# A change to a kernel

A Trainium2 kernel in raw Bass for eight cores. Each change is traced through the code before it is run; then its result is given, and at the end why.

## The kernel

This version passes the check below. Parts that the changes do not touch are left out, as marked.

~~~python
import os
from contextlib import ExitStack
import numpy as np
import ml_dtypes
import concourse.bass as bass
import concourse.mybir as mybir
from concourse.bass_utils import run_bass_kernel_spmd
F32 = mybir.dt.float32
BF16 = mybir.dt.bfloat16
F8 = mybir.dt.float8e4
AF = mybir.ActivationFunctionType
ALU = mybir.AluOpType
AX = mybir.AxisListType
H = 16
HD = 64
D = 1024
FF = 4096
P = 128
# ... lines 19 to 21 left out
NT = 32
LN_EPS = 1e-5
XSA_EPS = 1e-8
# ... lines 25 to 38 left out
def _consts():
    bf = ml_dtypes.bfloat16
    blk = np.zeros((P, P), dtype=np.float32)
# ... lines 42 to 54 left out
    def wait_ge(self, sem, val):
        if val <= 0 or self.met.get(sem.name, 0) >= val:
            return
        self.met[sem.name] = val
        self.e.wait_ge(sem, val)
class Turns:
    def __init__(self):
        self.at = {}
        self.used = 0
    def fill(self, key):
        self.at[key] = len(self.at)
        return self.at[key]
    def take(self, key):
        n = self.at[key]
        assert n == self.used, (key, n, self.used)
        self.used += 1
        return n
# ... lines 72 to 86 left out
    B, S, Dm = x.shape
# ... lines 88 to 106 left out
def emit_all(nc, stack):
    K = Ctx()
    S = Sems()
    K.S = S
    K.stack = stack
    K.nc = nc
    K.pe, K.ve, K.se = Eng(nc.tensor), Eng(nc.vector), Eng(nc.scalar)
    K.sp, K.gp = Eng(nc.sync), Eng(nc.gpsimd)
    K.T0, K.T1 = Turns(), Turns()
    K.x_in = nc.dram_tensor("x_in", [2, 2048, D], F32, kind="ExternalInput")
    K.x_out = nc.dram_tensor("x_out", [2, 2048, D], F32, kind="ExternalOutput")
    K.W = {k: nc.dram_tensor(k, dev_shape(k, s), F32, kind="ExternalInput")
# ... lines 119 to 123 left out
    K.s_xn0 = nc.dram_tensor("s_xn0", [NT, P, D], BF16)
    K.s_of = nc.dram_tensor("s_of", [NT, P, D], BF16)
    K.s_xn1 = nc.dram_tensor("s_xn1", [NT, P, D], BF16)
    K.s_q1 = nc.dram_tensor("s_q1", [NT, P, D], BF16)
    K.s_x1 = nc.dram_tensor("s_x1", [NT, P, D], F32)
    K.s_x2 = nc.dram_tensor("s_x2", [NT, P, D], F32)
    K.s_w1t = [nc.dram_tensor(f"s_w1t{i}", [32, P, D], F8) for i in (0, 1)]
    K.s_w2t = [nc.dram_tensor(f"s_w2t{i}", [32, P, D], F8) for i in (0, 1)]
    K.s_wT = {k: nc.dram_tensor("s_" + k + "T", [8, P, D], BF16) for k in ATTN1}
    K.ps = stack.enter_context(nc.psum_tensor("ps", [P, 4096], F32))
    def sb(name, shape, dt):
        return stack.enter_context(nc.sbuf_tensor(name, shape, dt))
    def sem(name):
        return stack.enter_context(nc.semaphore(name))
    K.ident = sb("ident", [P, P], BF16)
    K.mask = sb("mask", [P, P], BF16)
    K.blk = sb("blk", [P, P], BF16)
    K.ones = sb("ones", [P, P], F32)
    K.onesb = sb("onesb", [P, 64], BF16)
    K.epsc = sb("epsc", [P, 1], F32)
    K.nbg = sb("nbg", [P, 8], F32)
    K.b1c0 = sb("b1c0", [P, 32], F32)
    K.sums = sb("sums", [P, 64], F32)
    K.psum2 = sb("psum2", [P, 2], F32)
    K.ws = [sb(f"ws{i}", [P, 2], F32) for i in (0, 1)]
    K.th = sb("th", [P, 2], F32)
    K.thn = sb("thn", [P, 2], F32)
    K.s1all = sb("s1all", [P, NT], F32)
    S.c_ld = sem("c_ld")
    S.ph = sem("ph")
    S.t0, S.t0e = sem("t0_full"), sem("t0_free")
    S.t1, S.t1e = sem("t1_full"), sem("t1_free")
    S.wl = [sem(f"wn_ld{i}") for i in range(3)]
    S.stg = [sem(f"stage_st{i}") for i in range(2)]
    S.p_abs = sem("prep_abs")
    S.p_sum = sem("prep_sum")
    S.p_tern = sem("prep_tern")
    K.phase = 0
    K.wl_val = {}
    K.wl_cnt = [0, 0, 0]
    K.stg_base = [0, 0]
    with nc.allow_non_contiguous_dma(reason="one-time small bias loads"):
        sp = nc.sync
        sp.dma_start(K.ident[:], cd["c_ident"].ap()).then_inc(S.c_ld, 16)
        sp.dma_start(K.mask[:], cd["c_mask"].ap()).then_inc(S.c_ld, 16)
        sp.dma_start(K.blk[:], cd["c_blk"].ap()).then_inc(S.c_ld, 16)
        sp.dma_start(K.ones[:], cd["c_ones"].ap()).then_inc(S.c_ld, 16)
        sp.dma_start(K.onesb[:], cd["c_onesb"].ap()).then_inc(S.c_ld, 16)
        sp.dma_start(K.nbg[:], K.W["L0_attn_bg"].ap().rearrange(
            "(i p) -> p i", p=P)).then_inc(S.c_ld, 16)
        sp.dma_start(K.b1c0[:], K.W["L0_ffn_b1"].ap().rearrange(
            "(i p) -> p i", p=P)).then_inc(S.c_ld, 16)
    K.n_c = 7 * 16
    S.c_rdy = sem("c_rdy")
    K.ve.wait_ge(S.c_ld, K.n_c)
    nc.vector.memset(K.epsc[:], LN_EPS)
    nc.vector.drain()
    nc.vector.tensor_scalar_mul(K.nbg[:], K.nbg[:], -1.0)
    nc.vector.drain().then_inc(S.c_rdy, 1)
    for q in (K.pe, K.se):
        q.wait_ge(S.c_rdy, 1)
    phase1(K)
# ... lines 186 to 194 stand in the diff
    S = K.S
    K.nc.tensor.drain().then_inc(S.ph, 1)
    K.nc.vector.drain().then_inc(S.ph, 1)
    K.nc.scalar.drain().then_inc(S.ph, 1)
    K.nc.gpsimd.drain().then_inc(S.ph, 1)
    K.nc.sync.drain().then_inc(S.ph, 1)
    for q in (K.pe, K.ve, K.se, K.sp, K.gp):
        q.wait_ge(S.ph, 5 * K.phase)
def bank(K, b, n=1):
    return K.ps[:, b * 512:(b + n) * 512]
def t16(K, b, dt):
    return K.ps[:, b * 512:(b + 1) * 512].bitcast(dt)
def spread_row(K, dst, row, n, b0, loaded, done):
    K.pe.wait_ge(loaded, 16)
    for i in range(n // 512):
        mm = K.nc.tensor.matmul(bank(K, b0 + i), K.ones[0:1, :], row[:, i * 512:(i + 1) * 512],
                                start=True, stop=True)
    mm.then_inc(done, 1)
    K.ve.wait_ge(done, 1)
    K.nc.vector.tensor_copy(dst, bank(K, b0, n // 512))
def by_tile(ap, t):
    return ap.rearrange("p (t j c) -> p t j c", t=t, j=8)
def prep_buffers(K, sk, tag, nw):
    nc = K.nc
    K.nw = nw
    K.wn = [sk.enter_context(nc.sbuf_tensor(f"wn{tag}{i}", [P, D], F32)) for i in range(nw)]
    K.below = [sk.enter_context(nc.sbuf_tensor(f"below{tag}{i}", [P, D], BF16)) for i in (0, 1)]
    K.tern = [sk.enter_context(nc.sbuf_tensor(f"tern{tag}{i}", [P, D], F8)) for i in (0, 1)]
def prep_load_wn(K, L, n):
    gp, S = K.gp, K.S
# ... lines 225 to 228 left out
    elif m >= 0:
        gp.wait_ge(S.p_abs, 64 * L + m + 1)
    w = K.W[f"L{L}_ffn_W1" if n % 64 < 32 else f"L{L}_ffn_W2"]
    K.nc.gpsimd.dma_start(K.wn[s][:], w.ap()[n % 32]).then_inc(S.wl[s], 16)
    K.wl_val[(L, n)] = (s, K.wl_cnt[s] + 16)
    K.wl_cnt[s] += 16
def prep_abs(K, L, n):
    s, v = K.wl_val[(L, n)]
    K.se.wait_ge(K.S.wl[s], v)
    K.nc.scalar.activation(K.wn[s][:], K.wn[s][:], AF.Abs,
                           accum_out=K.sums[:, n:n + 1]).then_inc(K.S.p_abs, 1)
def prep_scale_pe(K, L):
    n = K.T0.fill(("scale", L))
    K.pe.wait_ge(K.S.t0e, n)
    K.pe.wait_ge(K.S.p_sum, L + 1)
    K.nc.tensor.matmul(K.ps[:, 6 * 512:6 * 512 + 2], K.ones[:], K.psum2[:],
                       start=True, stop=True).then_inc(K.S.t0, 1)
def prep_scale_ve(K, L):
    ve, S, v = K.ve, K.S, K.nc.vector
# ... lines 248 to 252 left out
    ve.wait_ge(S.t0, n + 1)
    v.tensor_scalar(K.ws[L][:], K.ps[:, 6 * 512:6 * 512 + 2], 1.0 / (FF * D),
                    1e-8 if L == 0 else 1e-5, ALU.mult, ALU.max).then_inc(S.t0e, 1)
# ... lines 256 to 260 left out
    ve, S, v = K.ve, K.S, K.nc.vector
# ... lines 262 to 269 left out
def prep_store(K, L, m):
    gp, S = K.gp, K.S
    gp.wait_ge(S.p_tern, 64 * L + m + 1)
    dst = K.s_w1t[L].ap()[m] if m < 32 else K.s_w2t[L].ap()[m - 32]
    K.nc.gpsimd.dma_start(dst, K.tern[m % 2][:]).then_inc(S.stg[m % 2], 16)
PREP1 = (0, 2, 4, 6, 8, 11, 12, 15)
def phase1(K):
    S, nc = K.S, K.nc
    with ExitStack() as sk:
        def sb(name, shape, dt):
            return sk.enter_context(nc.sbuf_tensor(name, shape, dt))
        def sem(name):
            return K.stack.enter_context(nc.semaphore(name))
        K.wproj = [sb("w" + c, [P, 8 * D], BF16) for c in "gvkq"]
        K.xt = [sb(f"xt{i}", [P, 2 * D], F32) for i in (0, 1)]
        K.xtok = [sb(f"xtok{i}", [P, D], BF16) for i in (0, 1)]
        K.xnb = [sb(f"xnb{i}", [P, 2 * D], BF16) for i in (0, 1)]
        K.kfm = [sb(f"kfm{i}", [P, 2 * D], BF16) for i in (0, 1)]
        K.qfm = [sb(f"qfm{i}", [P, 2 * D], BF16) for i in (0, 1)]
        K.vtok = [sb(f"vtok{i}", [P, 2 * D], BF16) for i in (0, 1)]
        K.ktok = [sb(f"ktok{i}", [P, 2 * D], BF16) for i in (0, 1)]
        K.G2 = [sb(f"G2{i}", [P, 2 * D], BF16) for i in (0, 1)]
        K.F = sb("F", [P, 2 * D], BF16)
        K.vtfm = sb("vtfm", [P, 2 * D], BF16)
        K.spg = [sb(f"spg{i}", [P, 512], F32) for i in (0, 1)]
        K.cs = [sb(f"cs{i}", [P, 513], F32) for i in (0, 1)]
        K.sm = [sb(f"sm{i}", [P, 4], F32) for i in (0, 1)]
        K.Tb = [sb(f"Tb{i}", [P, 16], F32) for i in (0, 1)]
        K.ees = sb("ees", [P, 16], F32)
        K.EE = [sb(f"EE{i}", [P, 16], F32) for i in (0, 1)]
        K.At = [sb(f"At{i}", [P, D], BF16) for i in (0, 1)]
        K.Wst = sb("Wst", [P, D], BF16)
        K.WT = sb("WT", [P, D], BF16)
        K.of = [sb(f"of{i}", [P, D], BF16) for i in (0, 1)]
        K.bn = sb("bn", [P, 24], F32)
        K.mv = sb("mv", [P, 4], F32)
        K.rl = sb("rl", [P, 2], F32)
        K.rstd = sb("rstd", [P, 2], F32)
        K.nb = sb("nb", [P, 2], F32)
        prep_buffers(K, sk, "a", 3)
        S.x_ld = [sem(f"x_ld{i}") for i in (0, 1)]
        S.xn_st = [sem(f"xn_st{i}") for i in (0, 1)]
        S.of_st = [sem(f"of_st{i}") for i in (0, 1)]
        S.wp_ld = [sem(f"wp_ld{i}") for i in range(4)]
        S.p_grp, S.a_h, S.v_h = sem("proj_done"), sem("proj_act"), sem("proj_ve")
        S.a_sp, S.v_cc, S.a_f = sem("softplus"), sem("gate_cc"), sem("gate_f")
        S.v_ee, S.a_ee = sem("ee_sum"), sem("ee_exp")
        S.v_st, S.a_rs, S.v_nb, S.a_xn = (sem("ln_stats"), sem("ln_rstd"),
                                          sem("ln_nb"), sem("ln_xn"))
        S.p_s, S.v_s = sem("score_done"), sem("score_mask")
        S.p_o, S.v_o = sem("out_done"), sem("out_gate")
        S.p_p, S.v_w = sem("state_done"), sem("state_decay")
        K.pcnt = {}
# ... lines 323 to 328 left out
        K.pcnt[(NB, 0)] = n
# ... lines 330 to 334 left out
        K.stg_base = [512, 512]
# ... lines 336 to 347 left out
def p1_pe(K):
    pe, S, t = K.pe, K.S, K.nc.tensor
    for it in range(-1, NB + 1):
        for g in range(16):
            if 0 <= it < NB:
# ... lines 353 to 356 left out
                xb = by_tile(K.xnb[it % 2], 2)
# ... lines 358 to 396 left out
    pe, S, t = K.pe, K.S, K.nc.tensor
# ... lines 398 to 421 left out
        at = K.At[oh % 2]
# ... lines 423 to 456 left out
        ps = t16(K, 6, BF16)
# ... lines 458 to 461 left out
    S, g = K.S, K.nc.gpsimd
# ... lines 463 to 474 left out
    se, S, a = K.se, K.S, K.nc.scalar
# ... lines 476 to 543 left out
    ve, S, v = K.ve, K.S, K.nc.vector
# ... lines 545 to 592 left out
    ve, S, v = K.ve, K.S, K.nc.vector
    sp, cs, sm, T = K.spg[g % 2], K.cs[g % 2], K.sm[g % 2], K.Tb[it % 2]
# ... lines 595 to 612 left out
    ve, S, v = K.ve, K.S, K.nc.vector
# ... lines 614 to 650 left out
    sp, S, s = K.sp, K.S, K.nc.sync
# ... lines 652 to 676 left out
def phase2(K):
    S, nc = K.S, K.nc
    with ExitStack() as sk:
        def sb(name, shape, dt):
            return sk.enter_context(nc.sbuf_tensor(name, shape, dt))
        def sem(name):
            return K.stack.enter_context(nc.semaphore(name))
        K.w1f = sb("w1f", [P, 32 * D], F8)
        K.w2f = sb("w2f", [P, 32 * D], F8)
        K.wo = sb("wo", [P, 8 * D], BF16)
        K.xnB = [sb(f"xnB{i}", [P, 4 * D], BF16) for i in (0, 1)]
        K.ofB = sb("ofB", [P, 4 * D], BF16)
        K.hT = sb("hT", [P, 32 * 512], BF16)
        K.xr = [sb(f"xr{i}", [P, D], F32) for i in range(4)]
        K.xc = sb("xc", [P, D], F32)
        K.qh = sb("qh", [P, D], BF16)
        K.xn1 = sb("xn1", [P, D], BF16)
        K.qst = [sb(f"qst{i}", [P, D], BF16) for i in (0, 1)]
        K.xst = [sb(f"xst{i}", [P, D], BF16) for i in (0, 1)]
        K.b2bc = sb("b2bc", [P, D], F32)
        K.b2row = sb("b2row", [1, D], F32)
        K.bn2 = sb("bn2", [P, 48], F32)
        K.mv2 = sb("mv2", [P, 8], F32)
        K.std = sb("std", [P, 4], F32)
        K.rs2 = sb("rs2", [P, 4], F32)
        K.qm = sb("qm", [P, 4], F32)
        prep_buffers(K, sk, "b", 2)
        S.w2_ld = [sem(f"w2_ld{i}") for i in range(8)]
        S.wo_ld = sem("wo_ld")
        S.b2_ld = sem("b2_ld")
        S.w1_ld = [sem(f"w1_ld{i}") for i in range(8)]
# ... lines 708 to 731 left out
def p2_pe(K):
    pe, S, t = K.pe, K.S, K.nc.tensor
    for n in range(NF + 1):
# ... lines 735 to 770 left out
        for tt in range(4):
            u = 4 * n + tt
            b0 = 2 + 2 * (u % 2)
# ... lines 774 to 809 left out
def p2_se(K):
    se, S, a = K.se, K.S, K.nc.scalar
    for n in range(NF + 1):
        for ft in range(32):
            h = 32 * n + ft
            if n < NF:
                se.wait_ge(S.p_f1, h + 1)
                se.wait_ge(S.p_f2, 4 * n)
                a.activation(K.hT[:, ft * 512:(ft + 1) * 512], bank(K, h % 2), AF.Gelu,
                             bias=K.b1c0[:, ft:ft + 1]).then_inc(S.a_g, 1)
# ... lines 820 to 823 left out
            if n >= 1 and ft >= 5 and ft < 26:
                tl = 4 * (n - 1) + (ft + 1) // 6 - 1
                if ft % 6 == 5:
# ... lines 827 to 829 left out
                    a.activation(K.xn1[:], K.xc[:], AF.Identity,
                                 scale=K.rs2[:, tl % 4:tl % 4 + 1]).then_inc(S.a_x1, 1)
# ... lines 832 to 838 left out
def p2_ve(K):
    ve, S, v = K.ve, K.S, K.nc.vector
    mv = K.mv2.ap().rearrange("p (t s) -> p t s", t=4)
    for n in range(NF + 1):
        for ft in range(32):
# ... lines 844 to 847 left out
            if n >= 1 and ft % 6 == 4 and ft < 24:
# ... lines 849 to 865 left out
                if tl >= 1:
                    ve.wait_ge(S.t0, K.T0.at[("q", tl - 1)] + 1)
# ... lines 868 to 872 left out
            if n >= 1 and ft >= 6 and ft % 6 == 0 and ft < 26:
                tl = 4 * (n - 1) + ft // 6 - 1
                k = K.T0.take(("q", tl))
                ve.wait_ge(S.t0, k + 1)
                ve.wait_ge(S.q_st[tl % 2], 16 * (tl // 2))
                v.tensor_copy(K.qst[tl % 2][:], t16(K, 6, BF16)).then_inc(S.t0e, 1)
            if n < NF and ft >= 28:
                tt = ft - 28
                ve.wait_ge(S.xr_ld[tt], 16 * (n + 1))
# ... lines 882 to 890 left out
        for tt in range(4):
# ... lines 892 to 894 left out
            v.tensor_tensor(K.xr[tt][:], K.xr[tt][:], bank(K, 2 + 2 * (u % 2), 2),
                            ALU.add).then_inc(S.v_acc, 1)
            v.drain()
            for q in (0, 1):
                v.bn_stats(K.bn2[:, tt * 12 + q * 6:tt * 12 + (q + 1) * 6],
                           K.xr[tt][:, q * 512:(q + 1) * 512])
            v.drain()
            v.bn_aggr(mv[:, tt, :], K.bn2[:, tt * 12:(tt + 1) * 12])
        v.drain().then_inc(S.v_mv, 1)
def p2_sp(K):
    sp, S, s = K.sp, K.S, K.nc.sync
    x = K.x_in.ap().rearrange("b (t p) d -> (b t) p d", p=P)
    def load_w(dst, src, q, done):
        s.dma_start(dst[:, q * 4 * D:(q + 1) * 4 * D].rearrange("p (t c) -> p t c", t=4),
                    src.ap()[4 * q:4 * q + 4].rearrange("t p c -> p t c")).then_inc(done[q], 16)
# ... lines 910 to 913 left out
    s.dma_start(K.b2row[:], K.W["L0_ffn_b2"].ap().rearrange("(o f) -> o f", o=1)).then_inc(S.b2_ld, 16)
    load_xb(0)
    for q in range(8):
        load_w(K.w1f, K.s_w1t[0], q, S.w1_ld)
    for n in range(NF + 1):
        for ft in range(32):
            h = 32 * n + ft
            if n == 0 and ft % 4 == 0:
                load_w(K.w2f, K.s_w2t[0], ft // 4, S.w2_ld)
# ... lines 923 to 928 left out
            if n < NF and ft in (6, 12, 18, 24):
                tt = ft // 6 - 1
                sp.wait_ge(S.v_q, 4 * (n - 1) + tt + 1)
                sp.wait_ge(S.x1_st[tt], 16 * n)
                s.dma_start(K.xr[tt][:], x[4 * n + tt]).then_inc(S.xr_ld[tt], 16)
            if n >= 1 and ft >= 7 and ft < 27 and ft % 6 in (1, 2):
                tl = 4 * (n - 1) + ft // 6 - 1
                if ft % 6 == 1:
                    sp.wait_ge(S.t0e, K.T0.at[("q", tl)] + 1)
                    s.dma_start(K.s_q1.ap()[tl], K.qst[tl % 2][:]).then_inc(S.q_st[tl % 2], 16)
                else:
                    sp.wait_ge(S.t1e, K.T1.at[("x1", tl)] + 1)
                    s.dma_start(K.s_xn1.ap()[tl], K.xst[tl % 2][:]).then_inc(S.xs_st[tl % 2], 16)
        if n == NF:
            break
        for tt in range(4):
            u = 4 * n + tt
            sp.wait_ge(S.v_acc, u + 1)
            s.dma_start(K.s_x1.ap()[u], K.xr[tt][:]).then_inc(S.x1_st[tt], 16)
    for i in range(4):
        sp.wait_ge(S.x1_st[i], 16 * NF)
# ... lines 950 to 1302 stand in the diff
        def sb(name, shape, dt):
            return sk.enter_context(nc.sbuf_tensor(name, shape, dt))
        def sem(name):
            return K.stack.enter_context(nc.semaphore(name))
        K.u1 = sb("u1", [P, 32 * D], F8)
        K.u2 = sb("u2", [P, 32 * D], F8)
        K.q1 = [sb(f"q1{i}", [P, D], BF16) for i in range(3)]
        K.x2 = [sb(f"x2{i}", [P, D], F32) for i in range(3)]
        K.h4 = [sb(f"h4{i}", [P, FF], BF16) for i in (0, 1)]
# ... lines 1312 to 1339 left out
def p4_pe(K):
    pe, S, t = K.pe, K.S, K.nc.tensor
    w1 = K.u1.ap().rearrange("p (i j r) -> p i j r", i=32, j=8)
    for it in range(NT + 1):
        for fc in range(8):
            n = 8 * it + fc
            if it < NT:
# ... lines 1347 to 1349 left out
                for j in range(8):
                    mm = t.matmul(bank(K, n % 2).rearrange("p (a b) -> p a b", a=4),
# ... lines 1352 to 1354 left out
            if it >= 1 and fc % 2 == 1:
# ... lines 1356 to 1358 left out
                if q % 2 == 0:
                    k = K.T0.fill(("h", it - 1, q))
                    pe.wait_ge(S.t0e, k)
                    ps = t16(K, 6, BF16)
                else:
                    k = K.T1.fill(("h", it - 1, q))
                    pe.wait_ge(S.t1e, k)
                    ps = t16(K, 7, BF16)
# ... lines 1367 to 1369 left out
                mm.then_inc(S.t0 if q % 2 == 0 else S.t1, 1)
        if it >= 1:
            u = it - 1
            pe.wait_ge(S.v_o4, u - 1)
            b0 = 2 + 2 * (u % 2)
            for ft in range(32):
                q = ft // 8
                pe.wait_ge(S.t1e if q % 2 else S.t0e,
# ... lines 1378 to 1384 left out
def p4_se(K):
    se, S, a = K.se, K.S, K.nc.scalar
# ... lines 1387 to 1402 left out
def p4_ve(K):
# ... lines 1404 to 1406 left out
    for it in range(NT + 1):
# ... lines 1408 to 1425 left out
        if it < NT:
# ... lines 1427 to 1437 left out
            for q in range(4):
                cols = slice(q * D, (q + 1) * D)
# ... lines 1440 to 1443 left out
        if it >= 1:
            u = it - 1
            ve.wait_ge(S.p_o4, u + 1)
            b0 = 2 + 2 * (u % 2)
            v.scalar_tensor_tensor(K.x2[u % 3][:], bank(K, b0, 2), K.s2[u % 2][:],
                                   K.x2[u % 3][:], ALU.mult, ALU.add).then_inc(S.v_o4, 1)
def p4_ve_max(K, it, fc):
    K.ve.wait_ge(K.S.a_g4, 8 * it + fc + 1)
    K.nc.vector.tensor_reduce(K.mx[:, fc:fc + 1], K.h4[it % 2][:, fc * 512:(fc + 1) * 512],
                              axis=AX.X, op=ALU.max, apply_absolute_value=True)
# ... lines 1454 to 1483 left out
~~~

## The check

Each version is built for the chip and then run in the instruction-level simulator with its race detector on. The run must end, and the outputs must be finite and agree with the reference within bounds. A version can fail by a data race, a semaphore race, a deadlock, NaN or inf, wrong values, a read of memory that it has not written, or a refusal by the build. The simulator fills memory that was never written with NaN and refuses most reads of bytes that still belong to an earlier tile.

## Change 1, to the kernel above

~~~diff
--- before.py
+++ after.py
@@ -186,9 +186,8 @@
     end_phase(K)
     phase2(K)
     end_phase(K)
-    for bi in (0, 1):
-        phase3(K, bi)
-        end_phase(K)
+    phase3(K)
+    end_phase(K)
     phase4(K)
 def end_phase(K):
     K.phase += 1
@@ -950,353 +949,364 @@
     for i in (0, 1):
         sp.wait_ge(S.q_st[i], 16 * NT // 2)
         sp.wait_ge(S.xs_st[i], 16 * NT // 2)
-QC = 4
 LAG = 2
-NP = 8
-def phase3(K, bi):
+NP = 6
+NU = 16
+NS = NU * 64
+NXH = 4
+def p3_plan(K):
+    K.wins = []
+    for m in range(64):
+        K.wins.append([])
+    for u in range(NU):
+        b, p = divmod(u, 8)
+        g = [("U", u, 0), ("U", u, 1)]
+        if p in (2, 3, 6, 7) and u < 14:
+            half = (u + 2) // 4
+            g += [("V", half, 8 * (p % 2) + t) for t in range(8)]
+        if u < 15:
+            g += [(c, u + 1, k) for k in range(4) for c in "KQ"]
+        if u in (8, 9):
+            g += [("W", 0, 16 * (u - 8) + t) for t in range(16)]
+        sizes = {2: (2, 0, 0, 0), 10: (3, 3, 3, 1), 18: (5, 5, 6, 2), 26: (7, 7, 7, 5)}[len(g)]
+        for c in range(4):
+            K.wins[4 * u + c], g = g[:sizes[c]], g[sizes[c]:]
+    K.wins[62] = [("W", 1, t) for t in range(8)]
+    K.wins[63] = [("W", 1, t) for t in range(8, 16)]
+    K.pro = [("V", 0, t) for t in range(16)] + [(c, 0, k) for k in range(4) for c in "KQ"]
+    K.F = {}
+    for g in K.pro:
+        K.F[g] = len(K.F)
+    for m in range(64):
+        if m >= 1:
+            K.F[("D", m - 1, 0)] = len(K.F)
+        for g in K.wins[m]:
+            K.F[g] = len(K.F)
+    K.F[("D", 63, 0)] = len(K.F)
+    K.tail = [("W", 1, t) for t in range(16, 32)]
+    for g in K.tail:
+        K.F[g] = len(K.F)
+def p3_pieces(K, i):
+    if i < 5:
+        return []
+    m, r = divmod(i - 5, 16)
+    if m > 63:
+        return []
+    if r == 0:
+        return [(("D", m - 1, 0), 0)] if m >= 1 else []
+    g = K.wins[m]
+    n = 8 * len(g)
+    span = 8 if m % 4 == 3 and len(g) <= 2 else 15
+    lo, hi = n * min(r - 1, span) // span, n * min(r, span) // span
+    return [(g[k // 8], k % 8) for k in range(lo, hi)]
+def phase3(K):
     S, nc = K.S, K.nc
     with ExitStack() as sk:
-        def sb(name, shape, dt, st=sk):
-            return st.enter_context(nc.sbuf_tensor(f"{name}{bi}", shape, dt))
+        def sb(name, shape, dt):
+            return sk.enter_context(nc.sbuf_tensor(name, shape, dt))
         def sem(name):
             return K.stack.enter_context(nc.semaphore(name))
-        K.kT = sb("kT", [P, 8 * 2048], BF16)
-        K.vk = sb("vk", [P, 16 * D], BF16)
-        K.uT = sb("uT", [P, 8 * 2048], BF16)
-        K.wqT = sb("wqT", [P, 8 * D], BF16)
+        K.xk = [sb(f"xk{i}_", [P, 4 * D], BF16) for i in range(6)]
+        K.wk = [sb(f"wk{i}_", [P, D], BF16) for i in (0, 1)]
+        K.wq = [sb(f"wq{i}_", [P, D], BF16) for i in (0, 1)]
+        K.wvT = sb("wvT", [P, 4 * D], BF16)
         K.woT = sb("woT", [P, 8 * D], BF16)
-        K.qT = sb("qT", [P, 8 * 512], BF16)
-        K.xk = [sb(f"xk{i}_", [P, 4 * D], BF16) for i in (0, 1)]
-        K.Oc = sb("Oc", [P, 512], F32)
-        K.Dc = sb("Dc", [P, 512], F32)
+        K.kT = [sb(f"kT{i}_", [P, 2048], BF16) for i in (0, 1)]
+        K.qT = [sb(f"qT{i}_", [P, 2048], BF16) for i in (0, 1)]
+        K.vk = sb("vk", [P, 6 * 2048], BF16)
+        K.uT = [sb(f"uT{i}_", [P, 2048], BF16) for i in (0, 1)]
+        K.at = sb("at", [P, 10 * 2048], BF16)
+        K.Pr = [sb(f"Pr{i}_", [P, D], BF16) for i in range(NP)]
+        K.utok = sb("utok", [P, 2048], BF16)
+        K.OD = sb("OD", [P, D], F32)
         K.prod = sb("prod", [P, 512], BF16)
         K.tq = sb("tq", [P, 512], F32)
         K.Rc = sb("Rc", [P, 512], F32)
-        K.ssq = sb("ssq", [P, 32], F32)
-        K.lsq = sb("lsq", [P, 32], F32)
-        K.rsv = sb("rsv", [P, 32], F32)
+        K.vsq = sb("vsq", [P, 512], F32)
+        K.ssq = sb("ssq", [P, 128], F32)
+        K.lsq = sb("lsq", [P, 128], F32)
+        K.rsv = sb("rsv", [P, 128], F32)
+        K.xh = [sb(f"xh{i}_", [P, 512], F32) for i in range(NXH)]
         K.nxs = sb("nxs", [P, 1], F32)
         K.xsr = sb("xsr", [1, 1], F32)
-        K.shc = sb("shc", [P, 1], F32)
         K.xeps = sb("xeps", [P, 1], F32)
-        with ExitStack() as ska:
-            K.wkT = sb("wkT", [P, 8 * D], BF16, ska)
-            K.wvT = sb("wvT", [P, 8 * D], BF16, ska)
-            K.vsq = sb("vsq", [P, D], F32, ska)
-            K.utok = [sb(f"utok{i}_", [P, D], BF16, ska) for i in (0, 1)]
-        with ExitStack() as skb:
-            K.Pr = [sb(f"Pr{i}_", [P, D], BF16, skb) for i in range(NP)]
-            K.at = [sb(f"at{i}_", [P, 8 * 512], BF16, skb) for i in (0, 1)]
-            K.xh = [sb(f"xh{i}_", [P, 512], F32, skb) for i in (0, 1)]
-        if bi == 0:
-            S.wk_ld, S.wv_ld, S.wq_ld, S.wo1_ld = (sem("wk_ld"), sem("wv_ld"),
-                                                   sem("wq_ld"), sem("wo1_ld"))
-            S.nx_ld, S.p_nx, S.v_nx = sem("nx_ld"), sem("nx_spread"), sem("nx_ready")
-            S.xk_ld = [sem(f"xk_ld{i}") for i in (0, 1)]
-            S.p_h3, S.a_h3, S.v_h3 = sem("kvq_done"), sem("kvq_act"), sem("kvq_ve")
-            S.v_ssq, S.a_rsv, S.v_ut = sem("v_ssq"), sem("v_rsqrt"), sem("u_tok")
-            S.p_qk, S.a_ex, S.p_av = sem("qk_done"), sem("exp_done"), sem("av_done")
-            S.v_od, S.v_pr, S.p_dot, S.v_t = (sem("o_copied"), sem("o_prod"),
-                                              sem("dot_done"), sem("dot_used"))
-            S.p_q3, S.v_q3 = sem("q_done"), sem("q_ve")
-            S.v_at = sem("attn_done")
-            S.p_wo, S.v_wo = sem("wo_done"), sem("wo_added")
-            S.xh_ld = [sem(f"xh_ld{i}") for i in (0, 1)]
-            S.x2_st = [sem(f"x2_st{i}") for i in (0, 1)]
-        p3_pe(K, bi)
-        p3_se(K, bi)
-        p3_ve(K, bi)
-        p3_sp(K, bi)
-def p3_group_free(K, bi, n):
-    if n < 0:
-        return
-    if n >= 64:
-        K.pe.wait_ge(K.S.a_h3, 40 * bi + n - 64 + 33)
-    elif n % 4 < 2:
-        K.pe.wait_ge(K.S.a_h3, 40 * bi + 2 * (n // 4) + n % 4 + 1)
-    else:
-        K.pe.wait_ge(K.S.v_h3, 32 * bi + 2 * (n // 4) + n % 4 - 1)
-def p3_pe(K, bi):
+        S.wk_ld = [sem(f"wk_ld{i}") for i in (0, 1)]
+        S.wq_ld = [sem(f"wq_ld{i}") for i in (0, 1)]
+        S.wv_ld, S.wo1_ld = sem("wv_ld"), sem("wo1_ld")
+        S.nx_ld, S.p_nx, S.v_nx = sem("nx_ld"), sem("nx_spread"), sem("nx_ready")
+        S.xk_ld = [sem(f"xk_ld{i}") for i in range(6)]
+        S.p_f, S.v_fe = sem("fill_done"), sem("fill_taken")
+        S.v_ssq, S.a_rsv, S.v_ut = sem("v_ssq"), sem("v_rsqrt"), sem("u_tok")
+        S.p_qk, S.a_ex, S.p_av = sem("qk_done"), sem("exp_done"), sem("av_done")
+        S.v_od, S.v_pr, S.v_at = sem("o_copied"), sem("o_prod"), sem("attn_done")
+        S.xh_ld = [sem(f"xh_ld{i}") for i in range(NXH)]
+        S.x2_st = [sem(f"x2_st{i}") for i in range(NXH)]
+        p3_plan(K)
+        p3_pe(K)
+        p3_se(K)
+        p3_ve(K)
+        p3_sp(K)
+def p3_vk(K, u, kt, par):
+    c = (u % 6) * 2048 + kt * P + par * 64
+    return K.vk[:, c:c + 64]
+def p3_pe(K):
     pe, S, t = K.pe, K.S, K.nc.tensor
-    wv = K.wvT.ap().rearrange("p (i j r) -> p i j r", i=8, j=8)
-    pe.wait_ge(S.nx_ld, 16 * (bi + 1))
-    t.matmul(bank(K, 7)[:, 0:1], K.ones[0:1, :], K.xsr[:], start=True,
+    pe.wait_ge(S.nx_ld, 16)
+    t.matmul(bank(K, 5)[:, 0:1], K.ones[0:1, :], K.xsr[:], start=True,
              stop=True).then_inc(S.p_nx, 1)
-    for n in range(72):
-        b, s, g = n // 16, n % 16 // 4, n % 4
-        ld = min(b, 4)
-        p3_group_free(K, bi, n - 2)
-        pe.wait_ge(S.xk_ld[ld % 2], 64 * bi + 16 * (ld // 2 + 1))
-        xb = by_tile(K.xk[ld % 2], 4)
-        o = bank(K, n % 2)
-        if n < 64 and g >= 2:
-            pe.wait_ge(S.wv_ld, 16 * (bi + 1))
-            for j in range(8):
-                mm = t.matmul(o.rearrange("p (a b) -> p a b", a=4), xb[:, s, j, :],
-                              wv[:, 4 * (g - 2):4 * (g - 2) + 4, j, :],
-                              start=j == 0, stop=j == 7)
-        else:
-            if n < 64:
-                e, w = 2 * s + g, K.wkT
-                pe.wait_ge(S.wk_ld, 16 * (bi + 1))
-            else:
-                e, w = n - 64, K.wqT
-                pe.wait_ge(S.wq_ld, 16 * (bi + 1))
-            for j in range(8):
-                mm = t.matmul(o.rearrange("p (a b) -> p a b", a=4),
-                              w[:, e * D + j * P:e * D + (j + 1) * P], xb[:, :, j, :],
-                              start=j == 0, stop=j == 7)
-        mm.then_inc(S.p_h3, 1)
-        if n % 4 == 3 and n >= 8:
-            tl = n // 4 - 2
-            k = K.T0.fill(("u", bi, tl))
-            pe.wait_ge(S.t0e, k)
-            pe.wait_ge(S.v_ut, 16 * bi + tl + 1)
-            ps = t16(K, 6, BF16)
-            for j in range(8):
-                mm = t.transpose(ps[:, j * P:(j + 1) * P],
-                                 K.utok[tl % 2][:, j * P:(j + 1) * P], K.ident[:])
-            mm.then_inc(S.t0, 1)
-    pe.wait_ge(S.v_nx, bi + 1)
-    pe.wait_ge(S.v_h3, 32 * (bi + 1))
-    pe.wait_ge(S.a_h3, 40 * (bi + 1))
-    pe.wait_ge(S.t0e, K.T0.at[("u", bi, 15)] + 1)
-    base = 512 * bi
-    for i in range(512 + LAG):
-        if i < 512:
-            qc, p, kt = i // 128, i // 16 % 8, i % 16
-            if qc >= 1:
-                pe.wait_ge(S.v_q3, 24 * bi + 8 * (qc - 1) + p + 1)
-            pe.wait_ge(S.a_ex, base + i - 1 if i >= 2 else 0)
+    pe.wait_ge(S.v_nx, 1)
+    for g in K.pro:
+        for j in range(8):
+            p3_pe_piece(K, g, j)
+    for i in range(NS + 6):
+        if i < NS:
+            u, qc, kt = i // 64, i // 16 % 4, i % 16
+            if i % 64 == 0:
+                pe.wait_ge(S.v_fe, K.F[("Q", u, 3)] + 1)
+            if i >= 2:
+                pe.wait_ge(S.a_ex, i - 1)
             b0 = 2 * (i % 2)
             for par in (0, 1):
                 rows = slice(par * 64, par * 64 + 64)
-                mm = t.matmul(bank(K, b0 + par),
-                              K.kT[rows, p * 2048 + kt * P:p * 2048 + (kt + 1) * P],
-                              K.qT[rows, p * 512:(p + 1) * 512], start=True, stop=True)
+                mm = t.matmul(bank(K, b0 + par), K.kT[u % 2][rows, kt * P:(kt + 1) * P],
+                              K.qT[u % 2][rows, qc * 512:(qc + 1) * 512], start=True, stop=True)
             mm.then_inc(S.p_qk, 1)
-        if i >= LAG:
-            i2 = i - LAG
-            qc, p, kt = i2 // 128, i2 // 16 % 8, i2 % 16
-            if kt == 0:
-                pe.wait_ge(S.v_od, 32 * bi + i2 // 16)
-            pe.wait_ge(S.a_ex, base + i2 + 1)
-            pr = K.Pr[i2 % NP]
-            for par in (0, 1):
-                hc = kt * D + p * P + par * 64
-                t.matmul(bank(K, 4)[par * 64:par * 64 + 64, :], K.vk[:, hc:hc + 64],
-                         pr[:, par * 512:(par + 1) * 512],
-                         start=kt == 0, stop=kt == 15, skip_group_check=True)
-            for par in (0, 1):
-                mm = t.matmul(bank(K, 5)[par * 64:par * 64 + 64, :], K.onesb[:],
-                              pr[:, par * 512:(par + 1) * 512],
-                              start=kt == 0, stop=kt == 15, skip_group_check=True)
-            mm.then_inc(S.p_av, 1)
-        if i < 512:
-            p3_pe_fill(K, bi, i)
-    p3_pe_dot(K, bi, 31)
-    p3_pe_wo(K, bi, 2 * 8 + 7, range(8))
-    for u in range(24, 32):
-        p3_pe_wo(K, bi, u, range(8))
-def p3_pe_fill(K, bi, i):
+        if LAG <= i < NS + LAG:
+            p3_pe_av(K, i - LAG)
+        for g, j in p3_pieces(K, i):
+            p3_pe_piece(K, g, j)
+    p3_pe_piece(K, ("D", 63, 0), 0)
+    for g in K.tail:
+        for j in range(8):
+            p3_pe_piece(K, g, j)
+def p3_pe_av(K, i):
     pe, S, t = K.pe, K.S, K.nc.tensor
-    qc, p, kt = i // 128, i // 16 % 8, i % 16
-    if kt == 5 and i >= 16:
-        p3_pe_dot(K, bi, i // 16 - 1)
-    if kt < 8:
-        qn, e = (qc + 1, p - 1) if p >= 1 else (qc, 7)
-        if 1 <= qn < QC:
-            u = 8 * (qn - 1) + e
-            ld = 4 + qn
-            pe.wait_ge(S.xk_ld[ld % 2], 64 * bi + 16 * (ld // 2 + 1))
-            pe.wait_ge(S.v_q3, 24 * bi + u)
-            mm = t.matmul(bank(K, 6).rearrange("p (a b) -> p a b", a=4),
-                          K.wqT[:, e * D + kt * P:e * D + (kt + 1) * P],
-                          by_tile(K.xk[ld % 2], 4)[:, :, kt, :], start=kt == 0, stop=kt == 7)
-            if kt == 7:
-                mm.then_inc(S.p_q3, 1)
+    u, kt = i // 64, i % 16
+    if kt == 0:
+        pe.wait_ge(S.v_od, i // 16)
+        pe.wait_ge(S.v_fe, K.F[("V", u // 4, 15)] + 1)
+    pe.wait_ge(S.a_ex, i + 1)
+    pr = K.Pr[i % NP]
+    for par in (0, 1):
+        t.matmul(bank(K, 4)[par * 64:par * 64 + 64, :], p3_vk(K, u, kt, par),
+                 pr[:, par * 512:(par + 1) * 512],
+                 start=kt == 0, stop=kt == 15, skip_group_check=True)
+    for par in (0, 1):
+        mm = t.matmul(bank(K, 5)[par * 64:par * 64 + 64, :], K.onesb[:],
+                      pr[:, par * 512:(par + 1) * 512],
+                      start=kt == 0, stop=kt == 15, skip_group_check=True)
+    mm.then_inc(S.p_av, 1)
+def p3_xk(K, b, tile):
+    n = 4 * b + tile // 4
+    K.pe.wait_ge(K.S.xk_ld[n % 6], 16 * (n // 6 + 1))
+    return by_tile(K.xk[n % 6], 4)
+def p3_pe_piece(K, g, j):
+    pe, S, t = K.pe, K.S, K.nc.tensor
+    kind, u, n = g
+    f = K.F[g]
+    bk = 6 + f % 2
+    if j == 0:
+        pe.wait_ge(S.v_fe, f - 1)
+    o = bank(K, bk)
+    last = j == 7
+    for par in (0, 1):
+        hs = slice(par * 64, par * 64 + 64)
+        if kind in "KQ":
+            xb = p3_xk(K, u // 8, 4 * n)
+            pe.wait_ge((S.wk_ld if kind == "K" else S.wq_ld)[u % 2], 16 * (u // 2 + 1))
+            w = (K.wk if kind == "K" else K.wq)[u % 2]
+            mm = t.matmul(o[hs].rearrange("p (a b) -> p a b", a=4),
+                          w[:, j * P + par * 64:j * P + par * 64 + 64], xb[:, :, j, :],
+                          start=j == 0, stop=j == 7, skip_group_check=True)
+        elif kind == "V":
+            xb = p3_xk(K, u // 2, n)
+            pe.wait_ge(S.wv_ld, 16 * (u + 1))
+            wv = K.wvT.ap().rearrange("p (i j r) -> p i j r", i=4, j=8)
+            mm = t.matmul(o[hs].rearrange("p (a b) -> p a b", a=4),
+                          xb[:, n % 4, j, hs], wv[:, :, j, :],
+                          start=j == 0, stop=j == 7, skip_group_check=True)
+        elif kind == "U":
+            pe.wait_ge(S.v_ut, 2 * u + n + 1)
+            c = (8 * n + j) * P
+            mm = t.transpose(t16(K, bk, BF16)[hs, j * P:(j + 1) * P],
+                             K.utok[:, c + par * 64:c + par * 64 + 64], K.ident[:])
+        elif kind == "W":
+            tt, hf = n // 2, n % 2
+            pe.wait_ge(S.wo1_ld, 16)
+            pe.wait_ge(S.v_at, 32 if u == 0 else 61 + n // 8)
+            w = K.woT.ap().rearrange("p (i j r) -> p i j r", i=8, j=8)
+            c = ((8 * u + j) % 10) * 2048 + tt * P + par * 64
+            mm = t.matmul(o[hs].rearrange("p (a b) -> p a b", a=4),
+                          K.at[:, c:c + 64], w[:, 4 * hf:4 * hf + 4, j, :],
+                          start=j == 0, stop=j == 7, skip_group_check=True)
+        else:
+            pe.wait_ge(S.v_pr, u + 1)
+            last = True
+            mm = t.matmul(o[hs], K.blk[:, hs], K.prod[:], start=True, stop=True,
+                          skip_group_check=True)
+    if last:
+        mm.then_inc(S.p_f, 1)
+def p3_se(K):
+    se, S, a = K.se, K.S, K.nc.scalar
+    p3_se_norm(K, 0)
+    for i in range(NS):
+        se.wait_ge(S.p_qk, i + 1)
+        if i >= NP:
+            se.wait_ge(S.p_av, i - NP + 1)
+        a.activation(K.Pr[i % NP][:], bank(K, 2 * (i % 2), 2), AF.Exp,
+                     bias=-14.0, scale=0.125).then_inc(S.a_ex, 1)
+        if i % 256 == 64 * 3 + 46 and i < 768:
+            p3_se_norm(K, i // 256 + 1)
+def p3_se_norm(K, half):
+    se, S, a = K.se, K.S, K.nc.scalar
+    se.wait_ge(S.v_ssq, 16 * (half + 1))
+    a.activation(K.lsq[:], K.ssq[:], AF.Ln, bias=K.xeps[:])
+    a.drain()
+    se.wait_ge(S.v_ut, 8 * half)
+    a.activation(K.rsv[:], K.lsq[:], AF.Exp, scale=-0.5).then_inc(S.a_rsv, 1)
+def p3_ve(K):
+    ve, S, v = K.ve, K.S, K.nc.vector
+    v.memset(K.xeps[:], XSA_EPS)
+    ve.wait_ge(S.p_nx, 1)
+    v.tensor_scalar_mul(K.nxs[:], bank(K, 5)[:, 0:1], -1.0)
+    v.drain().then_inc(S.v_nx, 1)
+    for g in K.pro:
+        p3_ve_take(K, g)
+        if g == ("V", 0, 15):
+            for hf in (0, 1):
+                p3_ve_utok(K, 0, hf)
+    for i in range(NS + 2):
+        if i % 16 == 1 and i >= 17:
+            p3_ve_end(K, (i - 17) // 16)
+        for g, j in p3_pieces(K, i):
+            if j == 7 or g[0] == "D":
+                p3_ve_take(K, g)
+        if i % 64 in (58, 61) and i // 64 < 15:
+            p3_ve_utok(K, i // 64 + 1, (i % 64 - 58) // 3)
+    p3_ve_take(K, ("D", 63, 0))
+    for g in K.tail:
+        p3_ve_take(K, g)
+def p3_ve_utok(K, u, hf):
+    ve, S, v = K.ve, K.S, K.nc.vector
+    half, pp = divmod(u, 4)
+    ve.wait_ge(S.a_rsv, half + 1)
+    if u >= 1:
+        ve.wait_ge(S.p_f, K.F[("U", u - 1, hf)] + 1)
+    c = (u % 6) * 2048 + hf * D
+    r = K.rsv.ap().rearrange("p (t h) -> p t h", t=16)[:, 8 * hf:8 * hf + 8, 2 * pp:2 * pp + 2]
+    v.tensor_tensor(K.utok[:, hf * D:(hf + 1) * D].rearrange("p (t h e) -> p t h e", t=8, h=2),
+                    K.vk[:, c:c + D].rearrange("p (t h e) -> p t h e", t=8, h=2),
+                    r.unsqueeze(3).broadcast_to([P, 8, 2, 64]), ALU.mult).then_inc(S.v_ut, 1)
+def p3_ve_end(K, m):
+    ve, S, v = K.ve, K.S, K.nc.vector
+    u, qc = divmod(m, 4)
+    ve.wait_ge(S.p_av, 16 * (m + 1))
+    v.drain()
+    v.tensor_copy(K.OD[:], bank(K, 4, 2)).then_inc(S.v_od, 1)
+    v.drain()
+    v.tensor_tensor(K.prod[:], K.OD[:, 0:512], K.uT[u % 2][:, qc * 512:(qc + 1) * 512],
+                    ALU.mult).then_inc(S.v_pr, 1)
+def p3_ve_take(K, g):
+    ve, S, v = K.ve, K.S, K.nc.vector
+    kind, u, n = g
+    f = K.F[g]
+    ps = bank(K, 6 + f % 2)
+    ve.wait_ge(S.p_f, f + 1)
+    if kind in "KQ":
+        ve.wait_ge(S.p_qk, 64 * (u - 1))
+        dst = (K.kT if kind == "K" else K.qT)[u % 2]
+        v.tensor_copy(dst[:, n * 512:(n + 1) * 512], ps).then_inc(S.v_fe, 1)
+    elif kind == "V":
+        ve.wait_ge(S.p_av, 64 * (4 * u - 2))
+        s0 = 4 * u % 6
+        vk = K.vk.ap().rearrange("p (s k) -> p s k", s=6)[:, :, n * P:(n + 1) * P]
+        src = ps.rearrange("p (s k) -> p s k", s=4)
+        k = min(4, 6 - s0)
+        if k < 4:
+            v.tensor_copy(vk[:, 0:4 - k], src[:, k:4])
+        v.tensor_copy(vk[:, s0:s0 + k], src[:, 0:k])
+        v.drain().then_inc(S.v_fe, 1)
+        sq = K.vsq.ap().rearrange("p (s k) -> p s k", s=4)
+        if k < 4:
+            v.tensor_tensor(sq[:, k:4], vk[:, 0:4 - k], vk[:, 0:4 - k], ALU.mult)
+        v.tensor_tensor(sq[:, 0:k], vk[:, s0:s0 + k], vk[:, s0:s0 + k], ALU.mult)
+        v.drain()
+        if u >= 1:
+            ve.wait_ge(S.a_rsv, u)
+        v.tensor_reduce(K.ssq[:, 8 * n:8 * n + 8], K.vsq.ap().rearrange("p (h e) -> p h e", h=8),
+                        axis=AX.X, op=ALU.add).then_inc(S.v_ssq, 1)
+    elif kind == "U":
+        v.tensor_copy(K.uT[u % 2][:, n * D:(n + 1) * D],
+                      t16(K, 6 + f % 2, BF16)).then_inc(S.v_fe, 1)
+    elif kind == "W":
+        k = 32 * u + n
+        ve.wait_ge(S.xh_ld[k % NXH], 16 * (k // NXH + 1))
+        v.tensor_tensor(K.xh[k % NXH][:], K.xh[k % NXH][:], ps, ALU.add).then_inc(S.v_fe, 1)
     else:
-        u = 8 * (qc - 1) + p - 1 if p >= 1 else 8 * (qc - 2) + 7
-        if u >= 0:
-            p3_pe_wo(K, bi, u, range(kt - 8, kt - 7))
-def p3_pe_dot(K, bi, m):
-    pe, S = K.pe, K.S
-    pe.wait_ge(S.v_pr, 32 * bi + m + 1)
-    n = max(0, m - 8)
-    if m == 31:
-        n = 23
-    pe.wait_ge(S.v_wo, 32 * bi + n)
-    K.nc.tensor.matmul(bank(K, 7), K.blk[:], K.prod[:], start=True,
-                       stop=True).then_inc(S.p_dot, 1)
-def p3_pe_wo(K, bi, u, js):
-    pe, S, t = K.pe, K.S, K.nc.tensor
-    qc, tt, hf = u // 8, u % 8 // 2, u % 2
-    pe.wait_ge(S.wo1_ld, 16 * (bi + 1))
-    pe.wait_ge(S.v_at, 32 * bi + 8 * (qc + 1))
-    pe.wait_ge(S.v_wo, 32 * bi + u)
-    m = 8 * (qc + 1) + u % 8 + 1 if u < 24 else 32
-    pe.wait_ge(S.v_t, 32 * bi + min(m, 32))
-    w = K.woT.ap().rearrange("p (i j r) -> p i j r", i=8, j=8)
-    for j in js:
-        mm = t.matmul(bank(K, 7).rearrange("p (a b) -> p a b", a=4),
-                      K.at[qc % 2][:, j * 512 + tt * P:j * 512 + (tt + 1) * P],
-                      w[:, 4 * hf:4 * hf + 4, j, :], start=j == 0, stop=j == 7)
-        if j == 7:
-            mm.then_inc(S.p_wo, 1)
-def p3_se(K, bi):
-    se, S, a = K.se, K.S, K.nc.scalar
-    for n in range(72):
-        b, s, g = n // 16, n % 16 // 4, n % 4
-        if n % 4 == 3 and 4 <= n < 68:
-            p3_se_norm(K, bi, n // 4 - 1)
-        if n < 64 and g >= 2:
-            continue
-        se.wait_ge(S.p_h3, 72 * bi + n + 1)
-        if n < 64:
-            e = 2 * s + g
-            dst = K.kT[:, e * 2048 + b * 512:e * 2048 + (b + 1) * 512]
-        else:
-            e = n - 64
-            dst = K.qT[:, e * 512:(e + 1) * 512]
-        a.activation(dst, bank(K, n % 2), AF.Copy).then_inc(S.a_h3, 1)
-    base = 512 * bi
-    for i in range(512):
-        se.wait_ge(S.p_qk, base + i + 1)
-        if i >= NP:
-            se.wait_ge(S.p_av, base + i - NP + 1)
-        a.activation(K.Pr[i % NP][:], bank(K, 2 * (i % 2), 2), AF.Exp,
-                     bias=K.shc[:], scale=0.125).then_inc(S.a_ex, 1)
-def p3_se_norm(K, bi, tl):
-    se, S, a = K.se, K.S, K.nc.scalar
-    c = slice(16 * (tl % 2), 16 * (tl % 2) + 16)
-    se.wait_ge(S.v_ssq, 16 * bi + tl + 1)
-    a.activation(K.lsq[:, c], K.ssq[:, c], AF.Ln, bias=K.xeps[:])
-    a.drain()
-    a.activation(K.rsv[:, c], K.lsq[:, c], AF.Exp, scale=-0.5).then_inc(S.a_rsv, 1)
-def p3_ve(K, bi):
-    ve, S, v = K.ve, K.S, K.nc.vector
-    v.memset(K.shc[:], -14.0)
-    v.memset(K.xeps[:], XSA_EPS)
-    ve.wait_ge(S.p_nx, bi + 1)
-    v.tensor_scalar_mul(K.nxs[:], bank(K, 7)[:, 0:1], -1.0)
-    v.drain().then_inc(S.v_nx, 1)
-    for tl in range(18):
-        if tl < 16:
-            for hf in (0, 1):
-                ve.wait_ge(S.p_h3, 72 * bi + 4 * tl + 3 + hf)
-                v.tensor_copy(K.vk[:, tl * D + hf * 512:tl * D + (hf + 1) * 512],
-                              bank(K, hf)).then_inc(S.v_h3, 1)
-            v.drain()
-            vt = K.vk[:, tl * D:(tl + 1) * D]
-            v.tensor_tensor(K.vsq[:], vt, vt, ALU.mult)
-            v.drain()
-            v.tensor_reduce(K.ssq[:, 16 * (tl % 2):16 * (tl % 2) + 16],
-                            K.vsq.ap().rearrange("p (h e) -> p h e", h=16),
-                            axis=AX.X, op=ALU.add).then_inc(S.v_ssq, 1)
-        if 1 <= tl < 17:
-            q = tl - 1
-            ve.wait_ge(S.a_rsv, 16 * bi + q + 1)
-            if q >= 2:
-                ve.wait_ge(S.t0, K.T0.at[("u", bi, q - 2)] + 1)
-            v.tensor_tensor(K.utok[q % 2].ap().rearrange("p (h e) -> p h e", h=16),
-                            K.vk[:, q * D:(q + 1) * D].rearrange("p (h e) -> p h e", h=16),
-                            K.rsv[:, 16 * (q % 2):16 * (q % 2) + 16].unsqueeze(2).broadcast_to([P, 16, 64]),
-                            ALU.mult).then_inc(S.v_ut, 1)
-        if tl >= 2:
-            p3_ve_unit(K, bi, tl - 2)
-    for m in range(33):
-        qc, p = m // 8, m % 8
-        if m >= 1:
-            u = 8 * (qc - 1) + p - 2 if p >= 2 else 8 * (qc - 2) + 6 + p
-            if 0 <= u < 24:
-                p3_ve_wo(K, bi, u)
-            p3_ve_pair(K, bi, m - 1)
-        if m < 32:
-            qn, e = (qc + 1, p - 1) if p >= 1 else (qc, 7)
-            if 1 <= qn < QC:
-                u = 8 * (qn - 1) + e
-                ve.wait_ge(S.p_q3, 24 * bi + u + 1)
-                v.tensor_copy(K.qT[:, e * 512:(e + 1) * 512], bank(K, 6)).then_inc(S.v_q3, 1)
-    for u in range(23, 32):
-        p3_ve_wo(K, bi, u)
-def p3_ve_unit(K, bi, q):
-    ve, S, v = K.ve, K.S, K.nc.vector
-    k = K.T0.take(("u", bi, q))
-    ve.wait_ge(S.t0, k + 1)
-    v.tensor_copy(K.uT.ap().rearrange("p (j t) -> p j t", j=8)[:, :, q * P:(q + 1) * P],
-                  t16(K, 6, BF16).rearrange("p (j t) -> p j t", j=8)).then_inc(S.t0e, 1)
-def p3_ve_pair(K, bi, m):
-    ve, S, v = K.ve, K.S, K.nc.vector
-    qc, p = m // 8, m % 8
-    ut = K.uT[:, p * 2048 + qc * 512:p * 2048 + (qc + 1) * 512]
-    ve.wait_ge(S.p_av, 512 * bi + 16 * (m + 1))
-    v.drain()
-    v.tensor_copy(K.Dc[:], bank(K, 5))
-    v.tensor_copy(K.Oc[:], bank(K, 4))
-    v.drain().then_inc(S.v_od, 1)
-    v.tensor_tensor(K.prod[:], K.Oc[:], ut, ALU.mult).then_inc(S.v_pr, 1)
-    ve.wait_ge(S.p_dot, 32 * bi + m + 1)
-    v.scalar_tensor_tensor(K.tq[:], bank(K, 7), K.nxs[:], ut, ALU.mult,
-                           ALU.mult).then_inc(S.v_t, 1)
-    v.reciprocal(K.Rc[:], K.Dc[:])
-    v.drain()
-    v.tensor_tensor(K.tq[:], K.tq[:], K.Oc[:], ALU.add)
-    v.drain()
-    if qc >= 2:
-        ve.wait_ge(S.p_wo, 32 * bi + 8 * (qc - 1))
-    v.tensor_tensor(K.at[qc % 2][:, p * 512:(p + 1) * 512], K.tq[:], K.Rc[:],
-                    ALU.mult).then_inc(S.v_at, 1)
-def p3_ve_wo(K, bi, u):
-    ve, S, v = K.ve, K.S, K.nc.vector
-    ve.wait_ge(S.p_wo, 32 * bi + u + 1)
-    ve.wait_ge(S.xh_ld[u % 2], 16 * (16 * bi + u // 2 + 1))
-    v.tensor_tensor(K.xh[u % 2][:], K.xh[u % 2][:], bank(K, 7), ALU.add).then_inc(S.v_wo, 1)
-def p3_sp(K, bi):
+        ut = K.uT[u // 4 % 2][:, (u % 4) * 512:(u % 4 + 1) * 512]
+        v.scalar_tensor_tensor(K.tq[:], ps, K.nxs[:], ut, ALU.mult, ALU.mult).then_inc(S.v_fe, 1)
+        v.reciprocal(K.Rc[:], K.OD[:, 512:D])
+        v.drain()
+        v.tensor_tensor(K.tq[:], K.tq[:], K.OD[:, 0:512], ALU.add)
+        v.drain()
+        c = (u // 4 % 10) * 2048 + (u % 4) * 512
+        v.tensor_tensor(K.at[:, c:c + 512], K.tq[:], K.Rc[:], ALU.mult).then_inc(S.v_at, 1)
+def p3_sp(K):
     sp, S, s = K.sp, K.S, K.nc.sync
-    def load_x(ld):
-        b = ld % 4
-        if ld >= 2:
-            n = 16 * (ld - 1) if ld < 6 else 72
-            sp.wait_ge(S.p_h3, 72 * bi + n)
-        if ld >= 7:
-            sp.wait_ge(S.p_q3, 24 * bi + 8 * (ld - 6))
-        s.dma_start(K.xk[ld % 2].ap().rearrange("p (t c) -> p t c", t=4),
-                    K.s_xn1.ap()[16 * bi + 4 * b:16 * bi + 4 * b + 4].rearrange("t p c -> p t c")
-                    ).then_inc(S.xk_ld[ld % 2], 16)
-    def load_w(dst, key, done):
-        s.dma_start(dst.ap().rearrange("p (i c) -> p i c", i=8),
-                    K.s_wT[key].ap().rearrange("i p c -> p i c")).then_inc(done, 16)
+    def load_x(n):
+        s.dma_start(K.xk[n % 6].ap().rearrange("p (t c) -> p t c", t=4),
+                    K.s_xn1.ap()[4 * n:4 * n + 4].rearrange("t p c -> p t c")
+                    ).then_inc(S.xk_ld[n % 6], 16)
+    def load_kq(u):
+        s.dma_start(K.wk[u % 2][:], K.s_wT["L1_attn_Wk"].ap()[u % 8]).then_inc(S.wk_ld[u % 2], 16)
+        s.dma_start(K.wq[u % 2][:], K.s_wT["L1_attn_Wq"].ap()[u % 8]).then_inc(S.wq_ld[u % 2], 16)
+    def load_wv(half):
+        s.dma_start(K.wvT.ap().rearrange("p (i c) -> p i c", i=4),
+                    K.s_wT["L1_attn_Wv"].ap()[4 * (half % 2):4 * (half % 2) + 4]
+                    .rearrange("i p c -> p i c")).then_inc(S.wv_ld, 16)
     s.dma_start(K.xsr[:], K.W["L1_attn_xsa_scale"].ap().rearrange("(o f) -> o f", o=1)
                 ).then_inc(S.nx_ld, 16)
     load_x(0)
-    load_w(K.wkT, "L1_attn_Wk", S.wk_ld)
-    load_w(K.wvT, "L1_attn_Wv", S.wv_ld)
-    load_x(1)
-    load_w(K.wqT, "L1_attn_Wq", S.wq_ld)
-    load_w(K.woT, "L1_attn_Wo", S.wo1_ld)
-    for ld in range(2, 7):
-        load_x(ld)
-    sp.wait_ge(S.t0e, K.T0.at[("u", bi, 15)] + 1)
-    for u in range(2):
-        p3_sp_half(K, bi, u, False)
-    for u in range(32):
-        if u == 8:
-            load_x(7)
-        p3_sp_half(K, bi, u, True)
-        if u + 2 < 32:
-            p3_sp_half(K, bi, u + 2, False)
-    for i in (0, 1):
-        sp.wait_ge(S.x2_st[i], 16 * 16 * (bi + 1))
-def p3_sp_half(K, bi, u, out):
+    load_wv(0)
+    for n in (1, 2, 3):
+        load_x(n)
+    load_kq(0)
+    load_kq(1)
+    s.dma_start(K.woT.ap().rearrange("p (i c) -> p i c", i=8),
+                K.s_wT["L1_attn_Wo"].ap().rearrange("i p c -> p i c")).then_inc(S.wo1_ld, 16)
+    load_x(4)
+    load_x(5)
+    for k in range(NXH):
+        p3_sp_half(K, k, False)
+    sp.wait_ge(S.p_f, K.F[("V", 0, 15)] + 1)
+    load_wv(1)
+    for g in K.pro[-1:] + [g for w in K.wins for g in w] + K.tail:
+        kind, u, n = g
+        if kind == "Q" and n == 3 and u + 2 < NU:
+            sp.wait_ge(S.p_f, K.F[g] + 1)
+            load_kq(u + 2)
+        if kind == "Q" and u == 7 and n < 2:
+            sp.wait_ge(S.p_f, K.F[g] + 1)
+            load_x(6 + n)
+        if kind == "V" and n == 15 and u < 3:
+            sp.wait_ge(S.p_f, K.F[g] + 1)
+            load_wv(u + 1)
+        if kind == "W":
+            p3_sp_half(K, 32 * u + n, True)
+            if 32 * u + n + NXH < 64:
+                p3_sp_half(K, 32 * u + n + NXH, False)
+    for i in range(NXH):
+        sp.wait_ge(S.x2_st[i], 16 * (64 // NXH))
+def p3_sp_half(K, k, out):
     sp, S, s = K.sp, K.S, K.nc.sync
-    tl, hf = 16 * bi + u // 2, u % 2
+    tl, hf = k // 2, k % 2
     cols = slice(hf * 512, (hf + 1) * 512)
     if out:
-        sp.wait_ge(S.v_wo, 32 * bi + u + 1)
-        s.dma_start(K.s_x2.ap()[tl][:, cols], K.xh[u % 2][:]).then_inc(S.x2_st[u % 2], 16)
+        sp.wait_ge(S.v_fe, K.F[("W", k // 32, k % 32)] + 1)
+        s.dma_start(K.s_x2.ap()[tl][:, cols], K.xh[k % NXH][:]).then_inc(S.x2_st[k % NXH], 16)
     else:
-        sp.wait_ge(S.x2_st[u % 2], 16 * (16 * bi + u // 2))
-        s.dma_start(K.xh[u % 2][:], K.s_x1.ap()[tl][:, cols]).then_inc(S.xh_ld[u % 2], 16)
+        sp.wait_ge(S.x2_st[k % NXH], 16 * (k // NXH))
+        s.dma_start(K.xh[k % NXH][:], K.s_x1.ap()[tl][:, cols]).then_inc(S.xh_ld[k % NXH], 16)
 def phase4(K):
     S, nc = K.S, K.nc
     with ExitStack() as sk:
~~~

### Trace

1. Hunks, in order.
   - The driver calls `phase3(K)` once instead of twice, so one `end_phase` goes.
   - `p3_plan` and `p3_pieces` are new: numbered fill groups U, V, K, Q, W, D alternate between banks 6 and 7 by `f % 2`.
   - `phase3` has new buffers (xk×6, vk of 6 slots, `at` of 10 slots, xh×4) and the new semaphores `p_f` and `v_fe`.
   - `p3_pe`, `p3_pe_av` and `p3_pe_piece` use score banks 0-3, AV banks 4-5 and fill banks 6/7.
   - `p3_se` and `p3_se_norm` take `bias=-14.0` and handle 16×8 norms per half.
   - `p3_ve` is rewritten; `p3_ve_utok`, `p3_ve_end` and `p3_ve_take` are new.
   - `p3_sp` and `p3_sp_half` have reloading keyed on `p_f` and `v_fe`.

2. Space, in bytes per partition: xk 49152, wk+wq 8192, wvT 8192, woT 16384, kT+qT 16384, vk 24576, uT 8192, at 40960, Pr 12288, utok 4096, OD 4096, prod 1024, tq+Rc+vsq 6144, the three 128-wide fp32 buffers 1536, xh 8192, scalars 12. The sum is 209420. The persistent buffers printed in `emit_all` add 1996, giving 211416. The Trainium skill puts usable SBUF near 208 KiB, so a little over 1,000 bytes remain. It fits on these figures.

3. Plan sizes. Unit 0 has 2 U and 8 K/Q, 10 groups; unit 2 adds 8 V, 18; unit 8 has 2+8+16 = 26; unit 15 has 2. Each tuple sums to its key. Unit 15 gets `(2,0,0,0)`, so window 60 holds two U groups; windows 62 and 63 are then overwritten with 8 W groups each. Sixteen more W groups are in `K.tail`. Every group has one index in `K.F`.

4. Are vk slots overwritten while needed? Half 1 has `s0 = 4`, slots 4,5,0,1, which replaces units 0 and 1; the wait is `S.p_av, 64 * (4 * u - 2)` = 128, both units finished. Half 2 uses slots 2-5 and waits for 384, so units 2-5 are finished. Half 3 uses slots 0-3 and waits for 640, so units 6-9 are finished. `utok` reads are on the same engine and come earlier, with the drains of `p3_ve_end` between them and the overwrite. Those waits close it.

5. Are kT and qT safe? The take for unit u waits for `p_qk` at 64*(u-1), so unit u-2, the last user of that parity, has been scored. The reader waits for `v_fe` past `("Q", u, 3)`, the last K/Q group of the unit. Ordered both ways.

6. `at` slots: `("W", 0, …)` reads slots 0-7 during units 8 and 9, while D then writes slots 8 and 9. Slot 0 is rewritten by D of window 40, taken in window 41. Its take waits for `p_f` at `f + 1`, and matmuls complete in program order, so all earlier W reads are finished.

7. xk reload: chunk 6 goes to slot 0 after `("Q", 7, 0)`, and chunk 7 to slot 1 after `("Q", 7, 1)`. Batch 0's V groups ended in unit 3. V half 2 needs chunks 6 and 7 only in unit 7, after those loads were issued in unit 6. `S.xk_ld[n % 6]` at 32 guards them. xh uses four slots with a load and a store semaphore each, and `v_fe` orders the store after the add.

8. Norms: ACT at i=238 waits for `v_ssq` 32. V half 1 ends in window 13, and its `utok` use is at i=250, later. `rsv` is rewritten only after `v_ut` reaches 8*half. No cycle appears. For the immediate bias, the Trainium skill says ACTIVATE accepts scale and bias as immediates; how the builder lowers it is not printed.

9. Fill protocol at an ordinary place. PE starts group f after `pe.wait_ge(S.v_fe, f - 1)`, so group f-2 in the same bank has been taken. VE waits for `p_f` at f+1 and adds one to `v_fe`, the V case by its drain. At i=17 VE's end(0) needs `p_av` 16; PE issues AV 15 at i=17. D(0) comes at i=21 on both, with `v_pr` 1 already requested. First trips agree. A middle trip, window 30, has D(29) at i=485 on both sides, after end(29) at i=481.

10. Do both loops cover the last window? PE runs `for i in range(NS + 6)`, NS=1024, so i reaches 1029. VE runs `for i in range(NS + 2)`, so i reaches 1025. Window 63 starts at i = 5 + 16*63 = 1013, and its r=15 is at i=1028. It has 8 groups, so the short-span clause `len(g) <= 2` does not apply; span is 15 and n is 64 pieces.

11. At VE's last trip, i=1025, r=12 and `hi = 64*12//15` = 51. VE has seen pieces 0 to 50. It takes a group only at `j == 7`: pieces 7, 15, 23, 31, 39, 47. Six groups, `("W",1,8)` to `("W",1,13)`, are taken. Piece 55 (`("W",1,14)`) falls in r=14 and piece 63 (`("W",1,15)`) in r=15, at i=1027 and 1028, which VE never visits.

12. Does later code pick those two up? After the loop VE calls `p3_ve_take(K, ("D", 63, 0))`, then only `K.tail`, which starts at W 16. No.

13. Let f be D(63)'s index; W 14 is f-2 and W 15 is f-1. VE has taken indices 0 to f-3, so `v_fe` stands at f-2. PE's W 14 needs f-3 and W 15 needs f-2: both start. PE then issues D(63), whose j=0 wait is `v_fe >= f - 1`. The value is f-2, and nothing else increments it.

14. VE sits in D(63)'s take at `ve.wait_ge(S.p_f, f + 1)`. PE has completed indices up to f-1, so `p_f` is f; the missing count comes from D(63)'s matmul, held by step 13. Each waits for the other on every schedule. SP is stuck as well, on `v_fe` for a later W store.

15. Remaining: T0/T1 have no use in the new phase, so phase 4's fill counts stay contiguous. Bank 5 is read into `nxs` with a drain before `v_nx`, which PE awaits. `prod` and `OD` are rewritten at i=16m+17, after D(m-1)'s take at 16m+5.

16. Forecast: nothing traced earlier is a race or unwritten read. The certain fault is the shortfall of two takes at the end of window 63, which should leave PE and VE waiting on each other. The immediate bias is the only earlier doubt, and the printed facts do not support a refusal.

Verdict before the run: it deadlocks (chance of passing: 3 in 100).

### Result

The version deadlocked.

~~~text
DeadlockException: Deadlock detected!
simulate(): machine quiescent with 5 timeline(s) still parked — deadlock:
  Core 0: PE waits for DVE, DVE waits for PE.
  Core 0: PE is stuck at I-31876 (EventSemaphore, just before kernel.py:1145): fill_taken (Sem204) is 333 and must be >= 334. DVE I-36929 (TensorScalarPtr, kernel.py:1247) would add 1, but comes 1 instruction after I-36928, where DVE is stuck; 16 more instructions would add to it.
  Core 0: DVE is stuck at I-36928 (EventSemaphore, just before kernel.py:1247): fill_done (Sem203) is 335 and must be >= 336. PE I-31879 (Matmult, kernel.py:1145) would add 1, but comes 3 instructions after I-31876, where PE is stuck; 16 more instructions would add to it.
  Core 0: ACT is stuck at I-37311 (EventSemaphore, just before kernel.py:1405): ph (Sem101) is 12 and must be >= 15. PE I-37304 (Drain, just before kernel.py:209) would add 1, but comes 278 instructions after I-31876, where PE is stuck; 2 more instructions would add to it.
  Core 0: SP is stuck at I-37236 (EventSemaphore, just before kernel.py:1306): fill_taken (Sem204) is 333 and must be >= 334. DVE I-36929 (TensorScalarPtr, kernel.py:1247) would add 1, but comes 1 instruction after I-36928, where DVE is stuck; 16 more instructions would add to it.
  Core 0: PL is stuck at I-37313 (EventSemaphore): ph (Sem101) is 12 and must be >= 15. PE I-37304 (Drain, just before kernel.py:209) would add 1, but comes 278 instructions after I-31876, where PE is stuck; 2 more instructions would add to it.
~~~

## Trying a fix

Steps 11 to 14 found this. D(63) has index 335: `fill_taken` at 333 is `v_fe` short of f-1 = 334, and `fill_done` at 335 is `p_f` short of 336. `range(NS + 2)` in `p3_ve` must cover the trips that `p3_pe` gives the pieces.

~~~diff
--- before.py
+++ after.py
@@ -1176,5 +1176,5 @@
             for hf in (0, 1):
                 p3_ve_utok(K, 0, hf)
-    for i in range(NS + 2):
+    for i in range(NS + 6):
         if i % 16 == 1 and i >= 17:
             p3_ve_end(K, (i - 17) // 16)
~~~

VE now reaches i = 1028, takes W 14 and W 15, and then D(63), in the order of `K.F`. The four added trips give no further `p3_ve_end` or `p3_ve_utok`, since `i % 16 == 1` last holds at 1025 and `i // 64 < 15` fails. No space is added. The tail then waits for `v_at` up to 64, which the 64 D takes supply. What remains is a race or wrong values that the deadlock hid, or a slip in left-out lines. Chance of passing: 88 in 100.

The patched version passed the check.

The run confirms that no second fault stood behind the deadlock in this check; the patched version was not run on a chip. The patch cures the fault: VE takes the two missed groups in the order of `K.F`. It adds no wait beyond those of the two missed takes and gives up no part of the change. Closing window 63 sooner in `p3_pieces`, so that its last piece comes by i = 1025, would be another place to mend.

## Why change 1 failed

The rule comes from the code: every group that `p3_pieces` gives to PE has to be taken by VE at its place in the order of `K.F`, in the loop or right after it, because PE's fill f waits until VE has taken group f-2 and VE's take of f waits for PE's fill f. Before the change VE had no such trip loop: `for m in range(33)` followed by `for u in range(23, 32)` took each Wo half by number. A chip would hang too (not run).

The trace in hindsight. The forecast was right, and by the real cause. Steps 10 to 14 decided it and hold: unequal loop bounds, two missed takes, then the paired waits. The space sum of step 2 recounts to 211416 bytes. The first result already settles that the version was built, so space and the immediate bias were not refused. The slot waits of step 4 and the reloading of step 7 recount correctly. The trace named no second fault, and the patched version passed with only the loop bound changed.

To carry over. When two engines each walk the same work schedule in their own loop, compare both loop bounds with the last trip on which the schedule yields work, and count the takes before the first group handled after the loop.
